# A change to a kernel

A Trainium2 kernel in Tile for eight cores. Each change is traced through the code before it is run; then its result is given, and at the end why.

## The inputs

From the reference program:

~~~python
kernel_name = 'mk_hybrid_d1_jaxref_r8_af849f'
~~~

The reference program's inputs, by name, type and shape, before any split over the cores:

~~~text
L0_attn_a_x: bfloat16 [8, 512, 128]
L0_attn_a_W_K: bfloat16 [16, 64, 128]
L0_attn_a_W_Q: bfloat16 [16, 64, 128]
L0_attn_a_W_V: bfloat16 [16, 64, 128]
L0_attn_a_W_O: bfloat16 [128, 1024]
L0_attn_b_attn_norm_w: bfloat16 [128]
L0_attn_b_Wq: bfloat16 [128, 1024]
L0_attn_b_Wk: bfloat16 [128, 1024]
L0_attn_b_Wv: bfloat16 [128, 1024]
L0_attn_b_Wo: bfloat16 [1024, 128]
L0_attn_b_attn_out_norm_w: bfloat16 [128]
L0_attn_b_mlp_norm_w: bfloat16 [128]
L0_attn_b_Wgate: bfloat16 [128, 512]
L0_attn_b_Wup: bfloat16 [128, 512]
L0_attn_b_Wdown: bfloat16 [512, 128]
L0_ffn_gamma: bfloat16 [128]
L0_ffn_beta: bfloat16 [128]
L0_ffn_Wr: bfloat16 [128, 8]
L0_ffn_br: bfloat16 [8]
L0_ffn_W1: bfloat16 [8, 128, 512]
L0_ffn_b1: bfloat16 [8, 512]
L0_ffn_W2: bfloat16 [8, 512, 128]
L0_ffn_b2: bfloat16 [8, 128]
~~~

## The kernel

This version passes the check below.

~~~python
from concourse import mybir
import concourse.bass as bass
from concourse.masks import make_identity
A = mybir.AluOpType
F = mybir.ActivationFunctionType
X = mybir.AxisListType.X
BF = mybir.dt.bfloat16
F32 = mybir.dt.float32
EPS = 1e-5
TB = {"mid": 2, "hp": 4, "big": 2, "sd": 2, "so": 2}
LIMIT = 0
def input_shard_spec():
    return {"L0_attn_a_x": (("core_a", "core_b", "hbm"), None, None)}
class K:
    def __init__(self, tc, ins, outs, s, ps):
        self.tc, self.nc, self.ins, self.outs, self.s, self.w, self.ps = tc, tc.nc, ins, outs, None, s, ps
        self.every = {}
    def load(self):
        nc, s, ins = self.nc, self.w, self.ins
        nc.scalar.preload_act_table_set("natural_log_exp_and_others")
        self.xb = s.tile([128, 4, 128], BF, name="xb")
        nc.sync.dma_start(out=self.xb[:].rearrange("p (t c) d -> p t c d", t=2), in_=ins["L0_attn_a_x"][0].rearrange("(t p c) d -> p t c d", t=2, c=2))
        self.wn = {}
        for k in "QKV":
            t = s.tile([128, 8, 128], BF, name="wn" + k)
            eng = nc.scalar if k == "K" else nc.sync
            eng.dma_start(out=t[:], in_=ins["L0_attn_a_W_" + k].rearrange("a h e -> (a h) e").rearrange("(p n) e -> p n e", n=8))
            self.wn[k] = t
        t = s.tile([128, 8, 128], BF, name="wnO")
        nc.sync.dma_start(out=t[:], in_=ins["L0_attn_a_W_O"].rearrange("e (n f) -> e n f", n=8))
        self.wn["O"] = t
        self.W1 = s.tile([128, 8, 512], BF, name="W1")
        self.W2 = s.tile([128, 8, 4, 128], BF, name="W2")
        self.b1 = s.tile([8, 512], BF, name="b1")
        self.b2 = s.tile([8, 128], BF, name="b2")
        self.Wr = s.tile([128, 8], BF, name="Wr")
        self.br = s.tile([1, 8], BF, name="br")
        nc.sync.dma_start(out=self.b1[:], in_=ins["L0_ffn_b1"][:])
        nc.sync.dma_start(out=self.b2[:], in_=ins["L0_ffn_b2"][:])
        nc.sync.dma_start(out=self.W2[:], in_=ins["L0_ffn_W2"].rearrange("e (c p) h -> p e c h", p=128))
        nc.sync.dma_start(out=self.br[:], in_=ins["L0_ffn_br"][None, :])
        vec = s.tile([128, 5], BF, name="vec")
        for i, k in enumerate(["L0_ffn_gamma", "L0_ffn_beta", "L0_attn_b_attn_norm_w", "L0_attn_b_attn_out_norm_w", "L0_attn_b_mlp_norm_w"]):
            nc.sync.dma_start(out=vec[:, i:i + 1], in_=ins[k][:, None])
        self.vecb = vec
        nc.sync.dma_start(out=self.Wr[:], in_=ins["L0_ffn_Wr"][:])
        nc.sync.dma_start(out=self.W1[:], in_=ins["L0_ffn_W1"].rearrange("e h f -> h e f"))
        self.Wb = {}
        for k in "vqk":
            t = s.tile([128, 1024], BF, name="Wb" + k)
            nc.sync.dma_start(out=t[:], in_=ins["L0_attn_b_W" + k][:])
            self.Wb[k] = t
        self.Wo = s.tile([128, 8, 128], BF, name="Wo")
        nc.sync.dma_start(out=self.Wo[:], in_=ins["L0_attn_b_Wo"][:].rearrange("(h p) d -> p h d", p=128))
        self.Wg = s.tile([128, 512], BF, name="Wg")
        self.Wu = s.tile([128, 512], BF, name="Wu")
        self.Wd = s.tile([128, 4, 128], BF, name="Wd")
        nc.sync.dma_start(out=self.Wg[:], in_=ins["L0_attn_b_Wgate"][:])
        nc.sync.dma_start(out=self.Wu[:], in_=ins["L0_attn_b_Wup"][:])
        nc.sync.dma_start(out=self.Wd[:], in_=ins["L0_attn_b_Wdown"][:].rearrange("(c p) d -> p c d", p=128))
    def consts(self):
        nc, s = self.nc, self.w
        self.idn = s.tile([128, 128], BF, name="idn")
        make_identity(nc, self.idn[:])
        self.ones = s.tile([128, 128], BF, name="ones")
        nc.vector.memset(self.ones[:], 1.0)
        self.IH = s.tile([128, 2, 128], BF, name="IH")
        self.MH = s.tile([128, 2, 128], BF, name="MH")
        nc.vector.memset(self.IH[:], 0.0)
        zero = s.tile([128, 2, 128], BF, name="zero")
        nc.vector.memset(zero[:], 0.0)
        for r in range(2):
            for q in range(2):
                nc.vector.tensor_copy(self.IH[64 * r:64 * r + 64, q, 64 * q:64 * q + 64], self.idn[64 * r:64 * r + 64, 64 * r:64 * r + 64])
            nc.gpsimd.affine_select(self.MH[64 * r:64 * r + 64], zero[64 * r:64 * r + 64], pattern=[[64, 2], [-1, 128]], compare_op=A.is_ge, fill=-1e10, base=0, channel_multiplier=1)
        self.epst = s.tile([128, 2], F32, name="epst")
        nc.vector.memset(self.epst[:, 0:1], EPS)
        self.mh = self.w.tile([128, 2], F32, name="mh")
        nc.vector.memset(self.mh[:], -0.5)
        nc.vector.memset(self.epst[:, 1:2], EPS * EPS)
        self.ut = s.tile([128, 128], BF, name="ut")
        nc.gpsimd.affine_select(self.ut[:], self.ones[:], pattern=[[1, 128]], compare_op=A.is_ge, fill=0.0, base=0, channel_multiplier=-1)
    def prep_a_T(self, k):
        nc, s, ps = self.nc, self.w, self.ps
        self.wT[k] = s.tile([128, 1024], BF, name="wT" + k)
        p = ps.tile([128, 8, 128], BF, name="wtp", tag="mid", bufs=2)
        for n in range(8):
            nc.tensor.transpose(p[:, n, :], self.wn[k][:, n, :], self.idn[:])
        return p
    def prep_a_E(self, k, p, lo, hi, eng):
        nc = self.nc
        t = self.wT[k]
        if k == "O":
            o, i = t[:, 128 * lo:128 * hi], p[:, lo:hi, :].rearrange("e n p -> e (n p)")
        else:
            o = t[:, 128 * lo:128 * hi].rearrange("e (p n) -> e n p", n=8)
            i = p[:, :, 16 * lo:16 * hi]
        (nc.scalar.copy if eng == "A" else nc.vector.tensor_copy)(o, i)
    def prep_moe_1(self):
        nc, s, ps = self.nc, self.w, self.ps
        self.vec = s.tile([128, 5], F32, name="vecf")
        nc.vector.tensor_copy(self.vec[:], self.vecb[:])
        p = ps.tile([128, 4, 8], BF, name="b1p", tag="mid", bufs=2)
        for c in range(4):
            nc.tensor.transpose(p[:, c, :], self.b1[:, 128 * c:128 * c + 128], self.idn[0:8, 0:8])
        self.b1T = s.tile([128, 4, 8], F32, name="b1T")
        nc.vector.tensor_copy(self.b1T[:], p[:])
        self.rb = s.tile([128, 4, 64], BF, name="rb")
        nc.gpsimd.memset(self.rb[:], 0.0)
        nc.vector.tensor_scalar(self.rb[:, :, ::9], self.b1T[:], 0.0, None, A.max)
        bp = ps.tile([128, 8], F32, name="brp", tag="mid", bufs=2)
        nc.tensor.matmul(bp[:], self.ones[0:1, :], self.br[:], start=True, stop=True)
        self.brB = s.tile([128, 8], F32, name="brB")
        nc.vector.tensor_copy(self.brB[:], bp[:])
        self.on8 = s.tile([8, 8], F32, name="on8")
        nc.gpsimd.memset(self.on8[:], 1.0)
    def prep_moe_2(self, ps, tag):
        nc = self.nc
        self.cp = ps.tile([8, 128], F32, name="cp", tag=tag, bufs=TB.get(tag, 1))
        for e in range(8):
            for c in range(4):
                nc.tensor.matmul(self.cp[:], self.rb[:, c, 8 * e:8 * e + 8], self.W2[:, e, c, :], start=(e == 0 and c == 0), stop=(e == 7 and c == 3))
    def prep_moe_3(self, ps, tag):
        nc, w = self.nc, self.w
        cf = w.tile([8, 128], F32, name="cf")
        nc.gpsimd.tensor_tensor(cf[:], self.rc[:], self.b2[:], A.add)
        tp = ps.tile([8, 128], F32, name="tp", tag=tag, bufs=TB.get(tag, 1))
        nc.tensor.matmul(tp[:], self.on8[:], cf[:], start=True, stop=True)
        self.dm = w.tile([8, 128], BF, name="dm")
        nc.vector.tensor_tensor(self.dm[:], tp[:], self.rc[:], A.subtract)
    def prep_b(self, step):
        nc, w, ps = self.nc, self.w, self.ps
        if step == 0:
            t = w.tile([128, 8, 128], BF, name="Wo2")
            nc.vector.tensor_scalar(t[:], self.Wo[:], self.vec[:, 3:4], None, A.mult)
            self.Wo2 = t
            self.WbT = {}
            self.M = w.tile([128, 1024], BF, name="M")
        if step < 2:
            k = "qk"[step]
            p = ps.tile([128, 8, 128], BF, name="wbp", tag="mid", bufs=2)
            for h in range(8):
                nc.tensor.transpose(p[:, h, :], self.Wb[k][:, 128 * h:128 * h + 128], self.idn[:])
            t = w.tile([128, 8, 128], BF, name="WbT" + k)
            nc.vector.tensor_copy(t[:], p[:])
            self.WbT[k] = t
        else:
            p = ps.tile([128, 4, 128], F32, name="mp", tag="mid", bufs=2)
            for n in range(4):
                h = 4 * (step - 2) + n
                nc.tensor.matmul(p[:, n, :], self.WbT["q"][:, h, :], self.WbT["k"][:, h, :], start=(n == 0), stop=(n == 3), skip_group_check=True)
            nc.vector.tensor_copy(self.M[:, 512 * (step - 2):512 * (step - 1)], p[:].rearrange("p n d -> p (n d)"))
    def ln_stats(self, x, T):
        nc, s = self.nc, self.s
        st = s.tile([128, 2, 6], F32, name="st", bufs=2)
        mv = s.tile([128, 2, 2], F32, name="mv", bufs=4)
        for c in range(2):
            nc.vector.bn_stats(st[:, c, :], x[:, 2 * T + c, :])
        for c in range(2):
            nc.vector.bn_aggr(mv[:, c, :], st[:, c, :])
        return mv
    def ln_rsqrt(self, mv, need2=True, pool=False):
        nc, s = self.nc, self.s
        r = s.tile([128, 2, 2], F32, name="r", bufs=4)
        lnv = s.tile([128, 2, 2], F32, name="lnv", bufs=4)
        for n in ((1, 0) if need2 else (1,)):
            if pool:
                if n == 1:
                    nc.vector.tensor_scalar(lnv[:, 1], mv[:, :, 1], 1.0 + EPS, EPS * EPS, A.mult, A.add)
                    nc.vector.tensor_scalar(lnv[:, 0], mv[:, :, 1], EPS, None, A.add)
                nc.gpsimd.tensor_tensor(r[:, n], lnv[:, n], self.mh[:], A.pow)
            else:
                if n == 1 and need2:
                    nc.scalar.activation(lnv[:, 1], mv[:, :, 1], F.Ln, scale=1.0 + EPS, bias=self.epst[:, 1:2])
                else:
                    nc.scalar.activation(lnv[:, n], mv[:, :, 1], F.Ln, bias=self.epst[:, 0:1])
                nc.scalar.activation(r[:, n], lnv[:, n], F.Exp, scale=-0.5)
        return r
    def ln_rows(self, x, T, mv, r):
        nc, s = self.nc, self.s
        xn = s.tile([128, 2, 128], BF, name="xn", bufs=4)
        for c in range(2):
            nc.vector.tensor_scalar(xn[:, c, :], x[:, 2 * T + c, :], mv[:, c, 0:1], r[:, 1, c:c + 1], A.subtract, A.mult)
        return mv, r, xn
    def ln_begin(self, x, T, need2=True):
        mv = self.ln_stats(x, T)
        return self.ln_rows(x, T, mv, self.ln_rsqrt(mv, need2))
    def warm(self, ps, tag, n):
        p = ps.tile([128, 2 if tag == "big" else 1, 512], F32, name="warm", tag=tag, bufs=TB.get(tag, 1))
        for i in range(n):
            self.nc.tensor.matmul(p[:, 0], self.idn[:], self.Wb["v"][:, 0:512], start=True, stop=True)
    def to_T(self, ps, tag, xn, out, scale=None, bias=None, act=False):
        nc = self.nc
        p = ps.tile([128, 2, 128], BF, name="tps", tag=tag, bufs=TB.get(tag, 1))
        for c in range(2):
            nc.tensor.transpose(p[:, c, :], xn[:, c, :], self.idn[:])
        if act:
            nc.scalar.activation(out, p[:], F.Copy, scale=scale)
        elif scale is None:
            nc.vector.tensor_copy(out, p[:])
        elif bias is None:
            nc.vector.tensor_scalar(out, p[:], scale, None, A.mult)
        else:
            nc.vector.tensor_scalar(out, p[:], scale, bias, A.mult, A.add)
    @staticmethod
    def tok(t, c):
        return t.rearrange("d (t p c) -> d t c p", t=2, c=2)[:, c // 2, c % 2, :]
    @staticmethod
    def half(t, T):
        return t[:, 256 * T:256 * T + 256].rearrange("d (p c) -> d c p", c=2)
    def attn_a(self, safe=False):
        nc, s, ps = self.nc, self.s, self.ps
        if not safe:
            self.wT = {}
            pk = self.prep_a_T("K")
            pq = self.prep_a_T("Q")
        xT = s.tile([128, 512], BF, name="xT")
        xns = [self.ln_begin(self.xb, T, need2=False)[2] for T in range(2)]
        if not safe:
            self.prep_a_E("K", pk, 0, 2, "A")
            self.prep_a_E("Q", pq, 0, 2, "A")
        for T in range(2):
            self.to_T(ps, "one" if T else "acc", xns[T], self.half(xT, T))
        if not safe:
            self.prep_a_E("K", pk, 2, 8, "A")
            self.prep_a_E("Q", pq, 2, 8, "A")
        v = s.tile([128, 4, 1024], BF, name="va")
        l = s.tile([128, 8, 4, 2], F32, name="l")
        self.l = l
        QK, SP, PP, VS, Z, ZP = {}, {}, {}, {}, {}, {}
        def vproj(hf, i):
            p = ps.tile([128, 512], F32, name="vp", tag="mid", bufs=2)
            nc.tensor.matmul(p[:], xT[:, 128 * i:128 * i + 128], self.wT["V"][:, 512 * hf:512 * hf + 512], start=True, stop=True)
            nc.vector.tensor_copy(v[:, i, 512 * hf:512 * hf + 512], p[:])
        def proj(p_):
            for k in "QK":
                p = ps.tile([128, 512], F32, name="qkp", tag="mid", bufs=2)
                nc.tensor.matmul(p[:], self.wT[k][:, 128 * p_:128 * p_ + 128], xT[:], start=True, stop=True)
                t = s.tile([128, 512], BF, name="t" + k, bufs=3)
                nc.vector.tensor_copy(t[:], p[:])
                QK[p_, k] = t
        units = {0: [(3, 0)], 1: [(2, 0), (0, 384)], 2: [(1, 0)]}
        def scores(p_, u):
            sp = ps.tile([128, 2, 512], F32, name="sp", tag="big", bufs=2)
            SP[p_, u] = sp
            for n, (i, o) in enumerate(units[u]):
                W = 128 * (i + 1)
                for h in range(2):
                    R = slice(64 * h, 64 * h + 64)
                    nc.tensor.matmul(sp[:, h, o:o + W], QK[p_, "K"][R, 128 * i:W], QK[p_, "Q"][R, 0:W], start=(n == 0), stop=False, skip_group_check=True)
            for i, o in units[u]:
                W = 128 * (i + 1)
                for q in range(2):
                    for h in range(2):
                        R = slice(64 * h, 64 * h + 64)
                        nc.tensor.matmul(sp[:, h, o + 128 * i + 64 * q:o + W], self.IH[R, q, :], self.MH[R, q, 64 * q:], start=False, stop=(q == 1), skip_group_check=True)
        def exps(p_, u):
            if u == 0:
                PP[p_] = s.tile([128, 4, 2, 512], BF, name="P", bufs=2)
            for i, o in units[u]:
                W = 128 * (i + 1)
                src = SP[p_, u][:, :, o:o + W]
                if safe:
                    nm = s.tile([128, 2, 2], F32, name="nm", bufs=2)
                    nc.vector.tensor_reduce(nm[:, 0], src, X, A.max)
                    nc.vector.tensor_scalar(nm[:, 1], nm[:, 0], -0.125, None, A.mult)
                for h in range(2):
                    bias = dict(bias=nm[:, 1, h:h + 1]) if safe else {}
                    nc.scalar.activation(PP[p_][:, i, h, 0:W], src[:, h], F.Exp, scale=0.125, accum_out=l[:, p_, i, h:h + 1], **bias)
        def vscale(p_):
            rl = s.tile([128, 4, 2], F32, name="rl", bufs=2)
            vs = s.tile([128, 4, 2, 64], BF, name="vs", bufs=2)
            vv = v[:, :, 128 * p_:128 * p_ + 128].rearrange("p c (h d) -> p c h d", h=2)
            if p_ < 7:
                nc.vector.reciprocal(rl[:], l[:, p_])
                nc.gpsimd.tensor_tensor(vs[:], vv, rl[:].unsqueeze(3).to_broadcast([128, 4, 2, 64]), A.mult)
            else:
                for i in (slice(2, 4), slice(0, 1), slice(1, 2)):
                    n = i.stop - i.start
                    nc.vector.reciprocal(rl[:, i], l[:, p_, i])
                    nc.vector.tensor_tensor(vs[:, i], vv[:, i], rl[:, i].unsqueeze(3).to_broadcast([128, n, 2, 64]), A.mult)
            VS[p_] = vs
        def pv(p_):
            if p_ < 7:
                zp = ps.tile([128, 512], F32, name="zp", tag="one", bufs=1)
            else:
                zp = ps.tile([128, 512], F32, name="zp7", tag="mid", bufs=2)
            for i in (3, 2, 0, 1):
                W = 128 * (i + 1)
                for h in range(2):
                    nc.tensor.matmul(zp[64 * h:64 * h + 64, 0:W], VS[p_][:, i, h, :], PP[p_][:, i, h, 0:W], start=(i == 3), stop=(i == 1), skip_group_check=True)
            z = s.tile([128, 512], BF, name="z", bufs=2)
            if p_ == 6:
                ZP[p_] = lambda: nc.scalar.copy(z[:], zp[:])
            elif p_ == 7:
                nc.scalar.copy(z[:, 256:512], zp[:, 256:512])
                nc.vector.tensor_copy(z[:, 0:256], zp[:, 0:256])
            else:
                nc.vector.tensor_copy(z[:], zp[:])
            Z[p_] = z
        outp = ps.tile([128, 4, 128], F32, name="outp", tag="acc", bufs=1)
        def outproj(p_):
            for c in range(4):
                nc.tensor.matmul(outp[:, c, :], self.tok(Z[p_][:], c), self.wT["O"][:, 128 * p_:128 * p_ + 128], start=(p_ == 0 and c == 0), stop=(p_ == 7 and c == 3), skip_group_check=True)
        proj(0)
        scores(0, 0)
        if not safe:
            pv_ = self.prep_a_T("V")
            self.prep_a_E("V", pv_, 0, 4, "D")
            self.prep_a_E("V", pv_, 4, 8, "D")
        for p_ in range(8):
            scores(p_, 1)
            exps(p_, 0)
            if p_ < 7:
                proj(p_ + 1)
            exps(p_, 1)
            scores(p_, 2)
            last = p_ == 7
            if last:
                self.warm(ps, "mid", 2)
            if p_ == 0:
                for i in range(4):
                    vproj(0, i)
                if not safe:
                    po = self.prep_a_T("O")
                    self.prep_a_E("O", po, 0, 8, "D")
            else:
                pv(p_ - 1)
            if p_ < 7:
                scores(p_ + 1, 0)
            exps(p_, 2)
            if p_ == 7:
                ZP[6]()
            vscale(p_)
            if 0 < p_ < 7:
                outproj(p_ - 1)
            if p_ < 4:
                vproj(1, p_)
            if p_ == 2 and not safe:
                self.prep_moe_1()
            if 3 <= p_ < 7 and not safe:
                self.prep_b(p_ - 3)
        self.warm(ps, "mid", 3)
        pv(7)
        outproj(6)
        self.warm(ps, "big", 1)
        outproj(7)
        if not safe:
            self.prep_moe_2(ps, "mid")
        x1 = s.tile([128, 4, 128], F32, name="x1")
        def add(T):
            C = slice(2 * T, 2 * T + 2)
            nc.vector.tensor_tensor(x1[:, C, :], outp[:, C, :], self.xb[:, C, :], A.add)
        add(0)
        mv0 = self.ln_stats(x1, 0)
        add(1)
        r0 = self.ln_rsqrt(mv0)
        ln0 = self.ln_rows(x1, 0, mv0, r0)
        if not safe:
            self.rc = self.w.tile([8, 128], F32, name="rc")
            nc.scalar.copy(self.rc[:], self.cp[:])
        mv1 = self.ln_stats(x1, 1)
        r1 = self.ln_rsqrt(mv1)
        ln = [ln0, lambda: self.ln_rows(x1, 1, mv1, r1)]
        return x1, ln
    def moe(self, ps, x, out, hooks):
        nc, s = self.nc, self.s
        xT = s.tile([128, 4, 128], BF, name="xTm")
        y = s.tile([128, 4, 128], F32, name="y")
        w = s.tile([128, 4, 8], F32, name="w")
        lp = ps.tile([128, 4, 8], F32, name="lp", tag="lp")
        ab = s.tile([128, 2, 4], F32, name="ab")
        ex_mk = {}
        def enter(T, ln):
            mv, r, xn = ln
            C = slice(2 * T, 2 * T + 2)
            self.to_T(ps, "misc", xn, xT[:, C, :], self.vec[:, 0:1], self.vec[:, 1:2])
            nc.gpsimd.tensor_scalar(ab[:, 0, C], r[:, 0, :], 1.0, None, A.add)
            nc.gpsimd.tensor_tensor(ab[:, 1, C], mv[:, :, 0], r[:, 0, :], A.mult)
            for c in range(2 * T, 2 * T + 2):
                nc.gpsimd.tensor_scalar(y[:, c, :], x[:, c, :], ab[:, 0, c:c + 1], ab[:, 1, c:c + 1], A.mult, A.subtract)
        def route1(T):
            C = slice(2 * T, 2 * T + 2)
            for c in range(2 * T, 2 * T + 2):
                nc.tensor.matmul(lp[:, c, :], xT[:, c, :], self.Wr[:], start=(c == 0), stop=True, skip_group_check=True)
            B = [128, 2, 8]
            lg = s.tile(B, F32, name="lg", bufs=2)
            nc.vector.tensor_tensor(lg[:], lp[:, C, :], self.brB[:].unsqueeze(1).to_broadcast(B), A.add)
            m8 = s.tile(B, F32, name="m8", bufs=2)
            for c in range(2):
                nc.vector.max(m8[:, c, :], lg[:, c, :])
            sh = s.tile(B, F32, name="sh", bufs=2)
            nc.vector.tensor_tensor(sh[:], lg[:], m8[:, :, 0:1].to_broadcast(B), A.subtract)
            ex = s.tile(B, F32, name="ex", bufs=2)
            nc.scalar.activation(ex[:], sh[:], F.Exp)
            mk = s.tile(B, F32, name="mk", bufs=2)
            nc.vector.tensor_tensor(mk[:], lg[:], m8[:, :, 1:2].to_broadcast(B), A.is_ge)
            return ex, mk
        def route2(T, exmk):
            ex, mk = exmk
            B = [128, 2, 8]
            C = slice(2 * T, 2 * T + 2)
            sm = s.tile([128, 2], F32, name="sm", bufs=2)
            nc.vector.tensor_reduce(sm[:], ex[:], X, A.add)
            nc.vector.tensor_tensor(mk[:], ex[:], mk[:], A.mult)
            rs = s.tile([128, 2], F32, name="rs", bufs=2)
            nc.vector.reciprocal(rs[:], sm[:])
            nc.vector.tensor_tensor(w[:, C, :], mk[:], rs[:].unsqueeze(2).to_broadcast(B), A.mult)
        def bias_rows():
            wb = s.tile([128, 4, 8], BF, name="wb")
            nc.vector.tensor_copy(wb[:], w[:])
            wtp = ps.tile([8, 4, 128], BF, name="wtp8", tag="misc")
            for c in range(4):
                nc.tensor.transpose(wtp[:, c, :], wb[:, c, :], self.idn[:])
            wT = s.tile([8, 4, 128], BF, name="wT8")
            nc.scalar.copy(wT[:], wtp[:])
            return wT
        def bias_add(wT):
            dp = ps.tile([128, 4, 128], F32, name="dp", tag="misc")
            for c in range(4):
                nc.tensor.matmul(dp[:, c, :], wT[:, c, :], self.dm[:], start=(c == 0), stop=(c == 3), skip_group_check=True)
            nc.vector.tensor_tensor(y[:], dp[:], y[:], A.add)
        class Item:
            def __init__(it, k, e, lo, n, dve):
                it.k, it.e, it.lo, it.n, it.dve = k, e, lo, n, dve
                it.h = s.tile([128, 4, 4, 128], BF, name="hid", bufs=4)
            def w1(it, f):
                N = 128 * it.n
                pair = it.n == 2 and (f in it.dve) == (f ^ 1 in it.dve)
                if not pair or f % 2 == 0:
                    it.p = ps.tile([128, 512], F32, name="hp", tag="hp", bufs=4)
                o = 256 * (f % 2) if pair else 0
                nc.tensor.matmul(it.p[:, o:o + N], self.W1[:, it.e, 128 * f:128 * f + 128], xT[:, it.lo:it.lo + it.n, :], start=(o == 0), stop=True, skip_group_check=True)
                if not pair:
                    it.relu(f, it.p, o)
                elif f % 2 == 1:
                    it.relu(f - 1, it.p, 0)
                    it.relu(f, it.p, 256)
            def relu(it, f, p, o):
                N = 128 * it.n
                b = self.b1T[:, f, it.e:it.e + 1]
                hv = it.h[:, f, 0:it.n, :].rearrange("p c n -> p (c n)")
                if f in it.dve:
                    nc.vector.tensor_scalar(hv, p[:, o:o + N], b, 0.0, A.add, A.max)
                else:
                    nc.scalar.activation(hv, p[:, o:o + N], F.Relu, bias=b)
            def w2(it, c):
                if c == 0:
                    it.yp = ps.tile([128, 4, 128], F32, name="yp", tag="yp", bufs=2)
                for f in range(4):
                    nc.tensor.matmul(it.yp[:, c, :], it.h[:, f, c, :], self.W2[:, it.e, f, :], start=(f == 0 and c == 0), stop=(f == 3 and c == it.n - 1), skip_group_check=True)
            def acc(it, last):
                for c in range(it.n):
                    g = it.lo + c
                    o = (out[g // 2][:, g % 2, :] if isinstance(out, list) else out[:, g, :]) if last else y[:, g, :]
                    nc.vector.scalar_tensor_tensor(o, it.yp[:, c, :], w[:, g, it.e:it.e + 1], y[:, g, :], A.mult, A.add)
        spec = [(0, 0), (1, 0), (0, 2), (1, 2), (2, None), (3, None), (4, None), (5, None), (6, 0), (7, 0), (6, 2), (7, 2)]
        relus = {0: (), 10: (), 11: (2, 3)}
        items = {}
        units = [(k, f) for k in range(len(spec)) for f in range(4)]
        ptr = [0]
        def advance(n):
            while ptr[0] < min(n, len(units)):
                k, f = units[ptr[0]]
                ptr[0] += 1
                if k not in items:
                    e, lo = spec[k]
                    items[k] = Item(k, e, 0 if lo is None else lo, 4 if lo is None else 2, relus.get(k, (3,)))
                items[k].w1(f)
        def route(T, part):
            if part == 1:
                ex_mk[T] = route1(T)
            else:
                route2(T, ex_mk[T])
        def run(enter1):
            for k in range(len(spec)):
                n = 2 if spec[k][1] is not None else 4
                for c in range(n):
                    advance(4 * k + 7 + c * 4 // n if k > 0 else 8)
                    items[k].w2(c)
                if k == 0:
                    route(0, 2)
                    enter1()
                    advance(11)
                    route(1, 1)
                if k == 11 and hooks.get("late"):
                    hooks["late"]()
                items[k].acc(spec[k][0] == 7)
                if k == 1:
                    route(1, 2)
                if k == 2 and not hasattr(self, "dm"):
                    self.prep_moe_3(ps, "misc")
                if k == 3:
                    wT = bias_rows()
                if k == 4:
                    bias_add(wT)
                if k == 9:
                    advance(48)
                if k in hooks:
                    hooks[k]()
        return enter, advance, route, run
    def attn_b_begin(self, ps, ln0, lnx, hT):
        nc, s = self.nc, self.s
        self.bv = v = s.tile([128, 4, 1024], BF, name="va")
        self.gwv = gwv = s.tile([128, 1024], BF, name="gwv")
        def vproj(hf, i):
            p = ps.tile([128, 512], F32, name="vpb", tag="hp", bufs=4)
            nc.tensor.matmul(p[:], hT[:, 128 * i:128 * i + 128], self.Wb["v"][:, 512 * hf:512 * hf + 512], start=True, stop=True)
            nc.scalar.copy(v[:, i, 512 * hf:512 * hf + 512], p[:])
        def gw(hf):
            p = ps.tile([128, 512], F32, name="gwp", tag="hp", bufs=4)
            nc.tensor.matmul(p[:], G[:], self.Wb["v"][:, 512 * hf:512 * hf + 512], start=True, stop=True)
            nc.scalar.activation(gwv[:, 512 * hf:512 * hf + 512], p[:], F.Copy, scale=self.vec[:, 2:3])
        gp = ps.tile([128, 128], F32, name="gpp", tag="hp", bufs=4)
        for c in range(2):
            nc.tensor.matmul(gp[:], ln0[2][:, c, :], ln0[2][:, c, :], start=(c == 0), stop=(c == 1))
        self.G = G = s.tile([128, 128], BF, name="G")
        nc.scalar.activation(G[:], gp[:], F.Copy, scale=self.vec[:, 2:3])
        vproj(0, 0)
        ln1 = lnx()
        vproj(0, 1)
        gw(0)
        return ln1
    def attn_b(self, x, ln, hT, x1):
        nc, s, ps = self.nc, self.s, self.ps
        x0 = s.tile([128, 4, 128], F32, name="x0")
        for T in range(2):
            mv, r, xn = ln[T]
            for c in range(2):
                nc.gpsimd.tensor_scalar(x0[:, 2 * T + c, :], x[:, 2 * T + c, :], mv[:, c, 0:1], r[:, 0, c:c + 1], A.subtract, A.mult)
        gwv, v = self.gwv, self.bv
        oT = s.tile([128, 8, 512], BF, name="oT")
        rr = s.tile([128, 8, 4], F32, name="rr")
        epst = self.epst
        Q, SP, AT, SQ = {}, {}, {}, {}
        def vproj(hf, i, eng):
            p = ps.tile([128, 512], F32, name="vp", tag="mid", bufs=2)
            nc.tensor.matmul(p[:], hT[:, 128 * i:128 * i + 128], self.Wb["v"][:, 512 * hf:512 * hf + 512], start=True, stop=True)
            (nc.scalar.copy if eng == "A" else nc.vector.tensor_copy)(v[:, i, 512 * hf:512 * hf + 512], p[:])
        def gw1():
            p = ps.tile([128, 512], F32, name="gwp1", tag="mid", bufs=2)
            nc.tensor.matmul(p[:], self.G[:], self.Wb["v"][:, 512:1024], start=True, stop=True)
            nc.vector.tensor_scalar(gwv[:, 512:1024], p[:], self.vec[:, 2:3], None, A.mult)
        def proj(h):
            p = ps.tile([128, 512], F32, name="qkp", tag="mid", bufs=2)
            nc.tensor.matmul(p[:], self.M[:, 128 * h:128 * h + 128], hT[:], start=True, stop=True)
            t = s.tile([128, 512], BF, name="tQ", bufs=3)
            nc.scalar.copy(t[:], p[:])
            Q[h] = t
        def scores(h):
            d = ps.tile([128, 4, 128], F32, name="sd", tag="sd", bufs=2)
            o = ps.tile([128, 4, 128], F32, name="so", tag="so", bufs=2)
            SP[h] = d, o
            def mm(out, j, i, first):
                nc.tensor.matmul(out, hT[:, 128 * j:128 * j + 128], Q[h][:, 128 * i:128 * i + 128], start=first, stop=True, skip_group_check=True)
            for b in range(2):
                mm(o[:, b], 2 * b, 2 * b + 1, b == 0)
                mm(d[:, 2 * b], 2 * b, 2 * b, b == 0)
                mm(d[:, 2 * b + 1], 2 * b + 1, 2 * b + 1, False)
        def scores_out(h):
            at = s.tile([128, 4, 128], BF, name="at", bufs=2)
            ao = s.tile([128, 2, 128], BF, name="ao", bufs=2)
            d, o = SP[h]
            nc.scalar.copy(ao[:], o[:, 0:2])
            nc.vector.tensor_tensor(at[:], d[:], self.ut[:].unsqueeze(1).to_broadcast([128, 4, 128]), A.mult)
            AT[h] = at, ao
        def o_mm(h):
            H = slice(128 * h, 128 * h + 128)
            op = ps.tile([128, 512], F32, name="op", tag="one", bufs=1)
            at, ao = AT[h]
            nc.tensor.matmul(op[:, 256:512], gwv[:, H], Q[h][:, 256:512], start=True, stop=False, skip_group_check=True)
            for b in range(2):
                o = 256 * b
                nc.tensor.matmul(op[:, o + 128:o + 256], v[:, 2 * b, H], ao[:, b], start=False, stop=False, skip_group_check=True)
            for b in range(2):
                o = 256 * b
                nc.tensor.matmul(op[:, o:o + 128], v[:, 2 * b, H], at[:, 2 * b], start=False, stop=False, skip_group_check=True)
                nc.tensor.matmul(op[:, o + 128:o + 256], v[:, 2 * b + 1, H], at[:, 2 * b + 1], start=False, stop=(b == 1), skip_group_check=True)
            sq = s.tile([128, 512], BF, name="sq", bufs=2)
            nc.scalar.copy(oT[:, h, :], op[:])
            if h == 7:
                nc.gpsimd.tensor_tensor(sq[:, 256:512], oT[:, h, 256:512], oT[:, h, 256:512], A.mult)
                nc.vector.tensor_tensor(sq[:, 0:256], oT[:, h, 0:256], oT[:, h, 0:256], A.mult)
            else:
                nc.gpsimd.tensor_tensor(sq[:], oT[:, h, :], oT[:, h, :], A.mult)
            SQ[h] = sq
        def sumsq(h, tgt):
            for c in range(4):
                nc.tensor.matmul(tgt[:, c:c + 1], self.tok(SQ[h][:], c), self.ones[:, 0:1], start=(c == 0), stop=True, skip_group_check=True)
        def rms(h, src):
            lm = s.tile([128, 4], F32, name="lm", bufs=2)
            nc.scalar.activation(lm[:], src, F.Ln, bias=epst[:, 0:1], scale=1.0 / 128)
            nc.scalar.activation(rr[:, h, :], lm[:], F.Exp, scale=-0.5)
        Y = {}
        def y_mm(h):
            Y[h] = yp = ps.tile([128, 4, 128], F32, name="yp", tag={6: "sd", 7: "so"}.get(h, "acc"), bufs={6: 2, 7: 2}.get(h, 1))
            for c in range(4):
                nc.tensor.matmul(yp[:, c, :], self.tok(oT[:, h, :], c), self.Wo2[:, h, :], start=(c == 0), stop=(c == 3), skip_group_check=True)
        def y_add(h, C=range(4)):
            for c in C:
                nc.vector.scalar_tensor_tensor(x1[:, c, :], Y[h][:, c, :], rr[:, h, c:c + 1], (x0 if h == 0 else x1)[:, c, :], A.mult, A.add)
        proj(0)
        vproj(0, 2, "D")
        scores(0)
        vproj(0, 3, "D")
        scores_out(0)
        proj(1)
        for h in range(1, 8):
            scores(h)
            scores_out(h)
            if h < 7:
                proj(h + 1)
            o_mm(h - 1)
            if h == 1:
                gw1()
            if 1 <= h <= 4:
                vproj(1, h - 1, "D" if h < 3 else "A")
            if h >= 3:
                y_mm(h - 3)
                y_add(h - 3)
            if h >= 2:
                tgt = SP[h][1][:, 2, 0:4]
                sumsq(h - 2, tgt)
                rms(h - 2, tgt)
        o_mm(7)
        y_mm(5)
        for h in (6, 7):
            tgt = ps.tile([128, 4], F32, name="ssp", tag="mid", bufs=2)[:]
            y_mm(h)
            sumsq(h, tgt)
            rms(h, tgt)
        self.warm(ps, "mid", 6)
        for T in range(2):
            for h in (5, 6, 7):
                y_add(h, range(2 * T, 2 * T + 2))
    def mlp_moe(self, ps, x, x1, out, hooks):
        nc, s = self.nc, self.s
        xs = s.tile([128, 4, 128], F32, name="xs")
        x3 = s.tile([128, 4, 128], F32, name="x1")
        hT = s.tile([128, 4, 128], BF, name="hTm")
        mT = s.tile([128, 4, 4, 128], BF, name="mT")
        def begin(T):
            ssq = s.tile([128, 2], F32, name="ssq", bufs=2)
            junk = s.tile([128, 128], F32, name="junk", bufs=2)
            for c in range(2):
                nc.scalar.activation(junk[:], x1[:, 2 * T + c, :], F.Square, accum_out=ssq[:, c:c + 1])
            lm = s.tile([128, 2], F32, name="lm2", bufs=2)
            r2 = s.tile([128, 2], F32, name="r2", bufs=2)
            nc.scalar.activation(lm[:], ssq[:], F.Ln, bias=self.epst[:, 0:1], scale=1.0 / 128)
            nc.scalar.activation(r2[:], lm[:], F.Exp, scale=-0.5)
            xn = s.tile([128, 2, 128], BF, name="xn", bufs=4)
            for c in range(2):
                nc.vector.tensor_scalar(xn[:, c, :], x1[:, 2 * T + c, :], r2[:, c:c + 1], None, A.mult)
            nc.gpsimd.tensor_tensor(xs[:, 2 * T:2 * T + 2, :], x[:, 2 * T:2 * T + 2, :], x1[:, 2 * T:2 * T + 2, :], A.add)
            self.to_T(ps, "misc", xn, hT[:, 2 * T:2 * T + 2, :], self.vec[:, 4:5])
        enter, advance, route, run = self.moe(ps, x3, out, hooks)
        def gate(T, f):
            p = ps.tile([128, 2, 2, 128], F32, name="gp", tag="hp", bufs=4)
            R = hT[:, 2 * T:2 * T + 2, :]
            nc.tensor.matmul(p[:, 0], self.Wg[:, 128 * f:128 * f + 128], R, start=True, stop=True, skip_group_check=True)
            nc.tensor.matmul(p[:, 1], self.Wu[:, 128 * f:128 * f + 128], R, start=False, stop=True, skip_group_check=True)
            th = s.tile([128, 2, 128], BF, name="th", bufs=4)
            nc.scalar.activation(th[:], p[:, 0], F.Tanh, scale=0.5)
            u2 = s.tile([128, 2, 128], BF, name="u2", bufs=4)
            nc.scalar.activation(u2[:], p[:, 1], F.Copy, scale=0.5)
            def rest():
                g2 = s.tile([128, 2, 128], BF, name="g2", bufs=4)
                nc.vector.scalar_tensor_tensor(g2[:], th[:], 1.0, p[:, 0], A.add, A.mult)
                nc.vector.tensor_tensor(mT[:, f, 2 * T:2 * T + 2, :], g2[:], u2[:], A.mult)
            return rest
        def down(T):
            dp = ps.tile([128, 2, 128], F32, name="dpm", tag="yp", bufs=2)
            for c in range(2):
                for f in range(4):
                    nc.tensor.matmul(dp[:, c, :], mT[:, f, 2 * T + c, :], self.Wd[:, f, :], start=(f == 0 and c == 0), stop=(f == 3 and c == 1), skip_group_check=True)
            nc.vector.tensor_tensor(x3[:, 2 * T:2 * T + 2, :], dp[:], xs[:, 2 * T:2 * T + 2, :], A.add)
        begin(0)
        begin(1)
        for f in range(4):
            gate(0, f)()
        a = [gate(1, f) for f in range(2)]
        down(0)
        mv0 = self.ln_stats(x3, 0)
        r0 = self.ln_rsqrt(mv0, pool=True)
        a[0]()
        ln0 = self.ln_rows(x3, 0, mv0, r0)
        a += [gate(1, f) for f in range(2, 4)]
        nc.scalar.preload_act_table_set("natural_log_exp_and_others")
        enter(0, ln0)
        advance(4)
        a[1]()
        a[2]()
        a[3]()
        down(1)
        mv1 = self.ln_stats(x3, 1)
        route(0, 1)
        r1 = self.ln_rsqrt(mv1)
        run(lambda: enter(1, self.ln_rows(x3, 1, mv1, r1)))
    def gather(self, mine, T):
        tc, nc = self.tc, self.nc
        if T not in self.every:
            self.every[T] = self.w.tile([128, 8, 2, 128], BF, name="every%d" % T)
        every = self.every[T]
        with tc.collective(replica_groups=[list(range(8))], shared_outs=[every[:]], sems=1) as cc:
            (recv,) = cc.sems
            cc.remote_dma_broadcast_einops(every[:], mine[:], remote_sem=recv, repeat="R p c d -> S p R c d")
            cc.wait_inc(recv, 16, acquire=[every[:]])
        o = self.outs[0].rearrange("r (t p c) d -> t p r c d", t=2, c=2)[T]
        nc.sync.dma_start(out=o[:, 0:4], in_=every[:, 0:4])
        nc.scalar.dma_start(out=o[:, 4:8], in_=every[:, 4:8])
    def guard(self, ps, tag):
        tc, nc, s, w = self.tc, self.nc, self.s, self.w
        lf = self.l[:].rearrange("p a b c -> p (a b c)")
        g = s.tile([128, 2, 64], BF, name="good")
        nc.gpsimd.tensor_scalar(g[:, 0], lf, 1e-15, None, A.is_ge)
        nc.gpsimd.tensor_scalar(g[:, 1], lf, 1e15, None, A.is_le)
        nc.gpsimd.tensor_tensor(g[:, 0], g[:, 0], g[:, 1], A.mult)
        p = ps.tile([128, 64], F32, name="gdp", tag=tag, bufs=TB.get(tag, 1))
        nc.tensor.matmul(p[:], self.ones[:], g[:, 0], start=True, stop=True)
        c = w.tile([128, 1], F32, name="gcount")
        nc.vector.tensor_reduce(c[:], p[:], X, A.add)
        f = w.tile([128, 16], BF, name="gflag")
        nc.vector.tensor_scalar(f[:], c[:].to_broadcast([128, 16]), 8192.0, None, A.is_lt)
        self.flags = w.tile([128, 8, 16], BF, name="gflags")
        with tc.collective(replica_groups=[list(range(8))], shared_outs=[self.flags[:]], sems=1) as cc:
            (recv,) = cc.sems
            cc.remote_dma_broadcast_einops(self.flags[:], f[:], remote_sem=recv, repeat="R p f -> S p R f")
            cc.wait_inc(recv, 16, acquire=[self.flags[:]])
    def guard_end(self, ps, tag):
        nc, w = self.nc, self.w
        c = w.tile([1, 1], F32, name="gany")
        nc.vector.tensor_reduce(c[:], self.flags[0:1, :, 0], X, A.max)
        self.any = w.tile([1, 1], mybir.dt.int32, name="ganyi")
        nc.vector.tensor_copy(self.any[:], c[:])
    def first(self, x2, x1b, safe):
        tc, s = self.tc, self.s
        hT = s.tile([128, 512], BF, name="xT")
        with tc.psum_pool(name="pa", bufs=1) as ps:
            self.ps = ps
            x1, ln = self.attn_a(safe)
        lnb = []
        with tc.psum_pool(name="pm1", bufs=1, reuse_waits="tile") as ps:
            def hook9():
                mv = self.ln_stats(x2, 0)
                lnb.append((mv, self.ln_rsqrt(mv)))
            def hook10():
                lnb[0] = self.ln_rows(x2, 0, *lnb[0])
            def late():
                self.to_T(ps, "misc", lnb[0][2], self.half(hT, 0), self.vec[:, 2:3], act=True)
            hooks = {9: hook9, 10: hook10, "late": late}
            if not safe:
                hooks[5] = lambda: self.guard(ps, "misc")
                hooks[7] = lambda: self.guard_end(ps, "misc")
            enter, advance, route, run = self.moe(ps, x1, x2, hooks)
            enter(0, ln[0])
            advance(4)
            route(0, 1)
            run(lambda: enter(1, ln[1]()))
            lnb.append(self.attn_b_begin(ps, lnb[0], lambda: self.ln_begin(x2, 1), hT))
            self.to_T(ps, "misc", lnb[1][2], self.half(hT, 1), self.vec[:, 2:3])
        with tc.psum_pool(name="pb", bufs=1, reuse_waits="tile") as ps:
            self.ps = ps
            self.attn_b(x2, lnb, hT, x1b)
    def second(self, x2, x1b, mine):
        with self.tc.psum_pool(name="pm2", bufs=1, reuse_waits="tile") as ps:
            self.mlp_moe(ps, x2, x1b, mine, {9: lambda: self.gather(mine[0], 0)})
            self.gather(mine[1], 1)
def kernel(tc, ins, outs):
    nc = tc.nc
    with tc.sbuf_pool(name="w", bufs=1) as w:
        k = K(tc, ins, outs, w, None)
        mine = [w.tile([128, 2, 128], BF, name="mine%d" % T) for T in range(2)]
        x2 = w.tile([128, 4, 128], F32, name="x2")
        x1b = w.tile([128, 4, 128], F32, name="x1b")
        with tc.sbuf_pool(name="s", bufs=1) as s:
            k.s = s
            with tc.manual_schedule():
                k.load()
                k.consts()
                k.first(x2, x1b, False)
                k.second(x2, x1b, mine)
                n = nc.values_load(k.any[:], min_val=0, max_val=1)
        with tc.If(n > LIMIT, preferred_fallthrough_block=False):
            with tc.sbuf_pool(name="s2", bufs=1) as s:
                k.s = s
                k.first(x2, x1b, True)
                k.second(x2, x1b, mine)
~~~

## The check

Each version is built for the chip and then run in the instruction-level simulator with its race detector on. The run must end, and the outputs must be finite and agree with the reference within bounds. A version can fail by a data race, a semaphore race, a deadlock, NaN or inf, wrong values, a read of memory that it has not written, or a refusal by the build. The simulator fills memory that was never written with NaN and refuses most reads of bytes that still belong to an earlier tile. Tile gives a tile its slot at its first write; tiles of one tag take their slots in the order in which the code first writes them, while other ready work may be reordered; a deadlock over slots is found when the kernel is built. The race detector takes semaphore waits and drains, with what follows from them, as order. Queue order serves between TensorE's matmuls and transposes, except in the row-tile case below; on another engine it does not order a compute instruction's write after an earlier compute instruction's read, whatever the distance. It also counts as data races, when nothing orders them, two engines on one PSUM bank and 32-partition quadrant, reads included; two matmuls from different row tiles of one tiling mode into one bank and quadrant; and two Pool instructions in which different Q7 cores both read or both write the same 16 partitions, the cores being counted from each operand's start partition. A wait on an engine's compute instruction covers its earlier compute instructions. Most reads of SBUF or PSUM bytes last written under another tensor's name are refused, padding included.

## Change 1, to the kernel above

~~~diff
--- before.py
+++ after.py
@@ -20,15 +20,19 @@
         nc.scalar.preload_act_table_set("natural_log_exp_and_others")
         self.xb = s.tile([128, 4, 128], BF, name="xb")
         nc.sync.dma_start(out=self.xb[:].rearrange("p (t c) d -> p t c d", t=2), in_=ins["L0_attn_a_x"][0].rearrange("(t p c) d -> p t c d", t=2, c=2))
-        self.wn = {}
-        for k in "QKV":
-            t = s.tile([128, 8, 128], BF, name="wn" + k)
-            eng = nc.scalar if k == "K" else nc.sync
-            eng.dma_start(out=t[:], in_=ins["L0_attn_a_W_" + k].rearrange("a h e -> (a h) e").rearrange("(p n) e -> p n e", n=8))
-            self.wn[k] = t
-        t = s.tile([128, 8, 128], BF, name="wnO")
-        nc.sync.dma_start(out=t[:], in_=ins["L0_attn_a_W_O"].rearrange("e (n f) -> e n f", n=8))
-        self.wn["O"] = t
+        self.wT = {}
+        for k in "QKVO":
+            t = s.tile([128, 1024], BF, name="wT" + k)
+            if k == "O":
+                nc.sync.dma_start_transpose(out=t[:].rearrange("f (n e) -> f n e", n=8), in_=ins["L0_attn_a_W_O"][:])
+            else:
+                nc.sync.dma_start_transpose(out=t[:].unsqueeze(1), in_=ins["L0_attn_a_W_" + k].rearrange("a h e -> (a h) e"))
+            self.wT[k] = t
+        self.WbT = {}
+        for k in "qk":
+            t = s.tile([128, 8, 128], BF, name="WbT" + k)
+            nc.sync.dma_start_transpose(out=t[:], in_=ins["L0_attn_b_W" + k][:])
+            self.WbT[k] = t
         self.W1 = s.tile([128, 8, 512], BF, name="W1")
         self.W2 = s.tile([128, 8, 4, 128], BF, name="W2")
         self.b1 = s.tile([8, 512], BF, name="b1")
@@ -46,10 +50,9 @@
         nc.sync.dma_start(out=self.Wr[:], in_=ins["L0_ffn_Wr"][:])
         nc.sync.dma_start(out=self.W1[:], in_=ins["L0_ffn_W1"].rearrange("e h f -> h e f"))
         self.Wb = {}
-        for k in "vqk":
-            t = s.tile([128, 1024], BF, name="Wb" + k)
-            nc.sync.dma_start(out=t[:], in_=ins["L0_attn_b_W" + k][:])
-            self.Wb[k] = t
+        t = s.tile([128, 1024], BF, name="Wbv")
+        nc.sync.dma_start(out=t[:], in_=ins["L0_attn_b_Wv"][:])
+        self.Wb["v"] = t
         self.Wo = s.tile([128, 8, 128], BF, name="Wo")
         nc.sync.dma_start(out=self.Wo[:], in_=ins["L0_attn_b_Wo"][:].rearrange("(h p) d -> p h d", p=128))
         self.Wg = s.tile([128, 512], BF, name="Wg")
@@ -62,6 +65,8 @@
         nc, s = self.nc, self.w
         self.idn = s.tile([128, 128], BF, name="idn")
         make_identity(nc, self.idn[:])
+        self.zero = s.tile([128, 512], BF, name="zero512")
+        nc.vector.memset(self.zero[:], 0.0)
         self.ones = s.tile([128, 128], BF, name="ones")
         nc.vector.memset(self.ones[:], 1.0)
         self.IH = s.tile([128, 2, 128], BF, name="IH")
@@ -80,22 +85,6 @@
         nc.vector.memset(self.epst[:, 1:2], EPS * EPS)
         self.ut = s.tile([128, 128], BF, name="ut")
         nc.gpsimd.affine_select(self.ut[:], self.ones[:], pattern=[[1, 128]], compare_op=A.is_ge, fill=0.0, base=0, channel_multiplier=-1)
-    def prep_a_T(self, k):
-        nc, s, ps = self.nc, self.w, self.ps
-        self.wT[k] = s.tile([128, 1024], BF, name="wT" + k)
-        p = ps.tile([128, 8, 128], BF, name="wtp", tag="mid", bufs=2)
-        for n in range(8):
-            nc.tensor.transpose(p[:, n, :], self.wn[k][:, n, :], self.idn[:])
-        return p
-    def prep_a_E(self, k, p, lo, hi, eng):
-        nc = self.nc
-        t = self.wT[k]
-        if k == "O":
-            o, i = t[:, 128 * lo:128 * hi], p[:, lo:hi, :].rearrange("e n p -> e (n p)")
-        else:
-            o = t[:, 128 * lo:128 * hi].rearrange("e (p n) -> e n p", n=8)
-            i = p[:, :, 16 * lo:16 * hi]
-        (nc.scalar.copy if eng == "A" else nc.vector.tensor_copy)(o, i)
     def prep_moe_1(self):
         nc, s, ps = self.nc, self.w, self.ps
         self.vec = s.tile([128, 5], F32, name="vecf")
@@ -134,22 +123,12 @@
             t = w.tile([128, 8, 128], BF, name="Wo2")
             nc.vector.tensor_scalar(t[:], self.Wo[:], self.vec[:, 3:4], None, A.mult)
             self.Wo2 = t
-            self.WbT = {}
             self.M = w.tile([128, 1024], BF, name="M")
-        if step < 2:
-            k = "qk"[step]
-            p = ps.tile([128, 8, 128], BF, name="wbp", tag="mid", bufs=2)
-            for h in range(8):
-                nc.tensor.transpose(p[:, h, :], self.Wb[k][:, 128 * h:128 * h + 128], self.idn[:])
-            t = w.tile([128, 8, 128], BF, name="WbT" + k)
-            nc.vector.tensor_copy(t[:], p[:])
-            self.WbT[k] = t
-        else:
-            p = ps.tile([128, 4, 128], F32, name="mp", tag="mid", bufs=2)
-            for n in range(4):
-                h = 4 * (step - 2) + n
-                nc.tensor.matmul(p[:, n, :], self.WbT["q"][:, h, :], self.WbT["k"][:, h, :], start=(n == 0), stop=(n == 3), skip_group_check=True)
-            nc.vector.tensor_copy(self.M[:, 512 * (step - 2):512 * (step - 1)], p[:].rearrange("p n d -> p (n d)"))
+        p = ps.tile([128, 4, 128], F32, name="mp", tag="mid", bufs=2)
+        for n in range(4):
+            h = 4 * step + n
+            nc.tensor.matmul(p[:, n, :], self.WbT["q"][:, h, :], self.WbT["k"][:, h, :], start=(n == 0), stop=(n == 3), skip_group_check=True)
+        nc.vector.tensor_copy(self.M[:, 512 * step:512 * (step + 1)], p[:].rearrange("p n d -> p (n d)"))
     def ln_stats(self, x, T):
         nc, s = self.nc, self.s
         st = s.tile([128, 2, 6], F32, name="st", bufs=2)
@@ -185,10 +164,10 @@
     def ln_begin(self, x, T, need2=True):
         mv = self.ln_stats(x, T)
         return self.ln_rows(x, T, mv, self.ln_rsqrt(mv, need2))
-    def warm(self, ps, tag, n):
+    def warm(self, ps, tag, n, rhs=None):
         p = ps.tile([128, 2 if tag == "big" else 1, 512], F32, name="warm", tag=tag, bufs=TB.get(tag, 1))
         for i in range(n):
-            self.nc.tensor.matmul(p[:, 0], self.idn[:], self.Wb["v"][:, 0:512], start=True, stop=True)
+            self.nc.tensor.matmul(p[:, 0], (self.ones if rhs is not None else self.idn)[:], self.Wb["v"][:, 0:512] if rhs is None else rhs[:], start=True, stop=True)
     def to_T(self, ps, tag, xn, out, scale=None, bias=None, act=False):
         nc = self.nc
         p = ps.tile([128, 2, 128], BF, name="tps", tag=tag, bufs=TB.get(tag, 1))
@@ -210,20 +189,14 @@
         return t[:, 256 * T:256 * T + 256].rearrange("d (p c) -> d c p", c=2)
     def attn_a(self, safe=False):
         nc, s, ps = self.nc, self.s, self.ps
+        xT = s.tile([128, 512], BF, name="xT")
         if not safe:
-            self.wT = {}
-            pk = self.prep_a_T("K")
-            pq = self.prep_a_T("Q")
-        xT = s.tile([128, 512], BF, name="xT")
-        xns = [self.ln_begin(self.xb, T, need2=False)[2] for T in range(2)]
-        if not safe:
-            self.prep_a_E("K", pk, 0, 2, "A")
-            self.prep_a_E("Q", pq, 0, 2, "A")
+            self.warm(ps, "mid", 5, self.zero)
+        mv = [self.ln_stats(self.xb, T) for T in range(2)]
+        r = [self.ln_rsqrt(mv[T], need2=False) for T in range(2)]
+        xns = [self.ln_rows(self.xb, T, mv[T], r[T])[2] for T in range(2)]
         for T in range(2):
             self.to_T(ps, "one" if T else "acc", xns[T], self.half(xT, T))
-        if not safe:
-            self.prep_a_E("K", pk, 2, 8, "A")
-            self.prep_a_E("Q", pq, 2, 8, "A")
         v = s.tile([128, 4, 1024], BF, name="va")
         l = s.tile([128, 8, 4, 2], F32, name="l")
         self.l = l
@@ -237,7 +210,7 @@
                 p = ps.tile([128, 512], F32, name="qkp", tag="mid", bufs=2)
                 nc.tensor.matmul(p[:], self.wT[k][:, 128 * p_:128 * p_ + 128], xT[:], start=True, stop=True)
                 t = s.tile([128, 512], BF, name="t" + k, bufs=3)
-                nc.vector.tensor_copy(t[:], p[:])
+                (nc.scalar.copy if p_ == 0 and k == "K" else nc.vector.tensor_copy)(t[:], p[:])
                 QK[p_, k] = t
         units = {0: [(3, 0)], 1: [(2, 0), (0, 384)], 2: [(1, 0)]}
         def scores(p_, u):
@@ -256,7 +229,7 @@
                         nc.tensor.matmul(sp[:, h, o + 128 * i + 64 * q:o + W], self.IH[R, q, :], self.MH[R, q, 64 * q:], start=False, stop=(q == 1), skip_group_check=True)
         def exps(p_, u):
             if u == 0:
-                PP[p_] = s.tile([128, 4, 2, 512], BF, name="P", bufs=2)
+                PP[p_] = s.tile([128, 4, 2, 512], BF, name="P", bufs=3)
             for i, o in units[u]:
                 W = 128 * (i + 1)
                 src = SP[p_, u][:, :, o:o + W]
@@ -304,10 +277,6 @@
                 nc.tensor.matmul(outp[:, c, :], self.tok(Z[p_][:], c), self.wT["O"][:, 128 * p_:128 * p_ + 128], start=(p_ == 0 and c == 0), stop=(p_ == 7 and c == 3), skip_group_check=True)
         proj(0)
         scores(0, 0)
-        if not safe:
-            pv_ = self.prep_a_T("V")
-            self.prep_a_E("V", pv_, 0, 4, "D")
-            self.prep_a_E("V", pv_, 4, 8, "D")
         for p_ in range(8):
             scores(p_, 1)
             exps(p_, 0)
@@ -318,28 +287,31 @@
             last = p_ == 7
             if last:
                 self.warm(ps, "mid", 2)
-            if p_ == 0:
-                for i in range(4):
-                    vproj(0, i)
-                if not safe:
-                    po = self.prep_a_T("O")
-                    self.prep_a_E("O", po, 0, 8, "D")
-            else:
+            if p_ > 1:
                 pv(p_ - 1)
             if p_ < 7:
                 scores(p_ + 1, 0)
             exps(p_, 2)
             if p_ == 7:
                 ZP[6]()
-            vscale(p_)
+            if p_ == 0:
+                vproj(0, 3)
+                vproj(0, 2)
+            if p_ == 1:
+                vproj(0, 1)
+                vproj(0, 0)
+                vscale(0)
+                pv(0)
+            if p_ > 0:
+                vscale(p_)
             if 0 < p_ < 7:
                 outproj(p_ - 1)
-            if p_ < 4:
-                vproj(1, p_)
-            if p_ == 2 and not safe:
+            if 1 < p_ < 6:
+                vproj(1, 5 - p_)
+            if p_ == 3 and not safe:
                 self.prep_moe_1()
-            if 3 <= p_ < 7 and not safe:
-                self.prep_b(p_ - 3)
+            if 5 <= p_ < 7 and not safe:
+                self.prep_b(p_ - 5)
         self.warm(ps, "mid", 3)
         pv(7)
         outproj(6)
~~~

### Trace

1. The hunks in order.
 - load: `wn` (four [128,8,128] bf16 tiles) goes; `wT` for Q, K, V, O and `WbT` for q, k now come from `nc.sync.dma_start_transpose`.
 - load: `Wb["q"]` and `Wb["k"]` go; `Wbv` stays.
 - consts: new `self.zero` [128,512] bf16, memset on VectorE.
 - `prep_a_T`, `prep_a_E` go, with their "mid" tiles.
 - prep_b: two steps instead of four, no PE transposes.
 - warm: optional `rhs`, with `ones` as weights.
 - attn_a start: five warm matmuls, statistics regrouped.
 - proj: the K copy of p_ = 0 moves to ScalarE.
 - exps: tag "P" bufs 2 → 3.
 - V and O prep go.
 - main loop: vproj(0,1), vproj(0,0), vscale(0), vproj(1,·), prep_moe_1 and prep_b move to other trips; pv(0) moves to a later place within p_ = 1.

2. Do the transposed loads give the old layout? Formerly `wn[p,n,e]` held row 8p+n, and prep_a_E wrote `"e (p n) -> e n p"`, so wT[e,row] = W[row,e]. Now a [1024,128] source goes to a [128,1,1024] target, which is the same mapping. For O, the old evacuation left wT[f,128n+e] = W_O[e,128n+f]; the target `"f (n e) -> f n e"` says the same. `WbT[k]` as [128,8,128] gives [e,h,d] from Wb[d,128h+e], matching the eight old transposes. The three agree on a single convention.

3. Are they legal, and do they corrupt each other? The Trainium skill (DMA page) asks for HWDGE, an SBUF destination, 2-byte dtype and a partition count that is a multiple of 16. These are on sync, the tiles are BF, the old plain sync loads of the same inputs into BF tiles involved no cast, and 1024 and 128 are multiples of 16. All six sit on the SP stream, so the two-stream corruption hazard has no second stream. The remote sends come far later, in guard and gather, behind data that depends on these weights.

4. New names. `self.zero` is written by the memset in consts before attn_a's warm, and `self.ones` likewise. The warm tile is [128,1,512] fp32, 2 KiB, one bank, tag "mid" with bufs 2. Its only accessors are PE writes, so its slot frees after the matmuls. No reader of `wn`, `Wb["q"]` or `Wb["k"]` is left: prep_b reads `WbT`, and warm and the vproj of attn_b read `Wb["v"]`.

5. Space. Removed per partition: 4 × 2048 for wn and 2 × 2048 for Wbq and Wbk, 12288 bytes. Added: 1024 for zero and one more "P" buffer of 4·2·512·2 = 8192, 9216 bytes. The total falls. PSUM in pool pa: mid 2, big 2 × 2 banks, one 1, acc 1, which is 8 banks.

6. prep_b: step = p_−5 is 0 at p_ = 5 and 1 at p_ = 6. h = 4·step+n covers 0..7, and M columns 0:512 and 512:1024 are filled. `self.vec`, read at step 0, is made by prep_moe_1 at p_ = 3, earlier. This closes.

7. Slots in the loop. Tag "big": scores(p,1) takes the slot freed by exps(p−1,1), scores(p,2) the one freed by exps(p,0), scores(p+1,0) the one freed by exps(p,1); each exps stands earlier in code than the scores needing its slot. Tag "one": to_T's T = 1 tile, then zp of pv(0), each evacuated by VectorE before the next. At p_ = 1, PP[0] and PP[1] are live; PP[2] starts after pv(0), within three buffers. pv(0) on PE needs vs from Pool, which needs v from VectorE copies of vproj matmuls already issued in front of it. No cycle appears.

8. First half of v. vproj(hf,i) writes `v[:, i, 512 * hf:512 * hf + 512]`. At p_ = 0, i = 3 and 2; at p_ = 1, i = 1 and 0; then vscale(0). vscale(0) reads `v[:, :, 0:128]`, all four i, all written. vscale(1) to vscale(3) read columns 128:512, likewise written. l[:,0] was complete after exps(0,2) at p_ = 0.

9. Second half: are columns 512:1024 written before vscale(4)? The line is `if 1 < p_ < 6: vproj(1, 5 - p_)`, standing after `vscale(p_)` in the same trip. By hand: p_ = 2 writes i = 3; p_ = 3 writes i = 2; p_ = 4 writes i = 1, after vscale(4); p_ = 5 writes i = 0, after vscale(5). In the kernel before the change, `vproj(1, p_)` for p_ < 4 ended at p_ = 3, one trip ahead of the first reader.

10. What does vscale(4) read? With p_ = 4, `vv = v[:, :, 128 * p_:128 * p_ + 128]` is v[:, 0:4, 512:640], and since p_ < 7 one Pool multiply reads all four i. Rows i = 3 and 2 exist; v[:,1,512:640] and v[:,0,512:640] have no write yet. vscale(5) at p_ = 5 reads v[:,0,640:768], still unwritten.
 Could reordering rescue it? The later vproj is a write after this read in code order, so the tracked dependence holds the write behind the read.

11. What is in those bytes? "va" is a pool-s tile of its own tag with one buffer, and attn_b's reuse of that tag comes later. No earlier tile of that slot exists in the first pass, so the bytes are not another tile's; they are never-written SBUF, filled with NaN. NaN times rl gives NaN in vs[:, 0:2]. pv(4) at p_ = 5 runs i = 3, 2, 0, 1; the i = 0 and i = 1 matmuls put NaN in zp[:, 0:256], which reaches z and, through outproj(4), outp, x1 and every later layer.

12. Remaining places. The K copy on ScalarE at p_ = 0 reads one "mid" bank that PE has finished, a tracked dependence. The `ln_stats` regrouping uses mv, r and lnv with bufs 4 and st with bufs 2, two live at most. The safe pass uses the same loop, hence the same order.

13. Weighing. The transposes, slots and space close. The second-half V projection runs one and two trips too late for vscale(4) and vscale(5); this is fixed by code order and occurs on every schedule. The build has no cycle or illegal operand to stop on, and no two accesses are left unordered. The read finds fresh memory rather than another tile's bytes, so the forecast is NaN arising at vscale(4) and carried onward; a report naming it a never-written read is the nearest alternative.

Verdict before the run: it produces NaN or inf (chance of passing: 3 in 100).

### Result

The version read memory that it had not written, or went out of bounds.

~~~text
concourse.bass_interp.WorkerFailure: Worker process crashed during simulation: 1 (exit code 1), 2 (exit code 1), 3 (exit code 1), 4 (exit code 1), 5 (exit code 1), 6 (exit code 1), 7 (exit code 1), 8 (exit code 1)
Worker 1 raised RuntimeError: Attempt to read data for sbuf tensor va_225 (id: 50) accessed memory that's partially uninitialized
(The other workers' errors are in this exception's `raised`, and on stderr.)
~~~

## Trying a fix

Step 10 found this fault: `va_225` is attn_a's `va` tile, and "partially uninitialized" fits rows 1 and 0 of its columns 512:640, unwritten at `vscale(4)`. Worker 1 reports it; all 8 exit. The repair must finish `vproj(1, i)` by trip 3.

~~~diff
--- before.py
+++ after.py
@@ -307,6 +307,7 @@
             if 0 < p_ < 7:
                 outproj(p_ - 1)
-            if 1 < p_ < 6:
-                vproj(1, 5 - p_)
+            if 1 < p_ < 4:
+                vproj(1, 7 - 2 * p_)
+                vproj(1, 6 - 2 * p_)
             if p_ == 3 and not safe:
                 self.prep_moe_1()
~~~

Trip 2 now writes rows 3 and 2, and trip 3 writes rows 1 and 0, so all four exist before `vscale(4)`. No space is added. Two projections per trip turn over both "mid" slots, as the first half already does in trips 0 and 1, and VectorE frees each. What remains is a value fault from the transposed loads or a race that the stopped run hid; neither shows in the code. Chance of passing: 88 in 100.

The patched version passed the check.

The run confirms that the patched version passes as a whole; it was not run on a chip. The patch cures the fault. It gives up the spread of `vproj(1, i)` over four trips, and no other place needs mending. "The repair must finish `vproj(1, i)` by trip 3" is too strict: calls in trip 4 ahead of `vscale(4)` would also do. The transposed loads and the extra "P" buffer were not tested alone.

## Why change 1 failed

The rule that decides the case comes from the check: a version can fail by a read of memory that it has not written, and here the read of `va` at `vscale(4)` is refused. The order comes from the code, and Tile keeps a later write behind the earlier read. Before the change, `vproj(1, p_)` under `p_ < 4` protected the same `vv` read by ending one trip ahead of it. A chip would multiply leftover SBUF bytes into the attention output, so it is harmed too (not run).

The trace in hindsight. Steps 9 and 10 decided it, and their trips and columns recount correctly. The named outcome was wrong: step 13 said "the forecast is NaN arising at vscale(4)", while the read itself was refused, so the NaN path of step 11 was never reached. Step 13 did name that refusal as the nearest alternative.

Step 7 is false in "scores(p,1) takes the slot freed by exps(p−1,1)": with two slots and the order (0,0), (0,1), (0,2), (1,0), (1,1), the slot comes from exps(p−1,2). That exps also stands earlier in code, so the no-cycle finding survives.

Step 13 is loose in "one and two trips too late for vscale(4) and vscale(5)": for vscale(4), row i = 1 comes in the same trip but behind the read, and i = 0 a trip later; for vscale(5) only i = 0 is late, in the same trip behind the read. Step 3 calls the old loads of the same inputs sync loads, but K's was issued from `nc.scalar`; that queue is HWDGE too, so its no-cast argument stands.

The patched version was built and simulated to the end with the transposed loads in it, so no doubt of steps 3, 5 and 7 is left as far as the check goes; the chip is not run.

To carry over. When producer calls are respread over the trips of an unrolled loop, list for each trip which slices are written before the consumer's line and compare that with everything its access pattern reads; here each trip's `vproj(1, 5 - p_)` stood behind the `vscale` that read all four i.
